# A change to a kernel

A Trainium2 kernel in raw Bass. Each change is traced through the code before it is run; then its result is given, and at the end why.

## The inputs

From the reference program:

~~~python
kernel_name = 'mk_decoder_preln_d1_seqx_r4_11f102'
~~~

The reference program's inputs, by name, type and shape:

~~~text
x: float32 [32, 256, 256]
ctx_1024: float32 [32, 256, 256]
L0_attn_ln1_w: float32 [256]
L0_attn_ln1_b: float32 [256]
L0_attn_ln2_w: float32 [256]
L0_attn_ln2_b: float32 [256]
L0_attn_att_tmk: float32 [1, 1, 256]
L0_attn_att_tmv: float32 [1, 1, 256]
L0_attn_att_tmr: float32 [1, 1, 256]
L0_attn_time_decay: float32 [256]
L0_attn_time_first: float32 [256]
L0_attn_Wk: float32 [256, 256]
L0_attn_Wv: float32 [256, 256]
L0_attn_Wr: float32 [256, 256]
L0_attn_Wo: float32 [256, 256]
L0_attn_ffn_tmk: float32 [1, 1, 256]
L0_attn_ffn_tmr: float32 [1, 1, 256]
L0_attn_Wkey: float32 [1024, 256]
L0_attn_Wrec: float32 [256, 256]
L0_attn_Wval: float32 [256, 1024]
L0_ffn_U1: float32 [256, 64]
L0_ffn_V1: float32 [64, 1024]
L0_ffn_b1: float32 [1024]
L0_ffn_U2: float32 [1024, 64]
L0_ffn_V2: float32 [64, 256]
L0_ffn_b2: float32 [256]
~~~

## The kernel

This version passes the check below. Parts that the changes do not touch are left out, as marked.

~~~python
from contextlib import ExitStack
import concourse.bass as bass
from concourse import mybir
ALU = mybir.AluOpType
ACT = mybir.ActivationFunctionType
AX = mybir.AxisListType
F32 = mybir.dt.float32
P = 128
C = 256
CH = C // P
T = 256
SEQ = 2
W = SEQ * T
TT = W // P
NH, HD = 16, 16
FF = 1024
FT = FF // P
# ... lines 18 to 24 left out
HB = 4
NB = NH // HB
# ... lines 27 to 32 stand in the diff
        parts.append(("rect", i, at))
        at += HB * (HB * i) * HD
    for r in range(HB):
        parts.append(("row", r, at))
        at += NB * (r + 1) * HD
    return parts, at
def value_parts():
    parts, at = [], 0
    for i in range(NB):
        keys = HB * (i + 1)
# ... lines 43 to 45 left out
def build(nc, x, ctx, vecs, b2, wk, wv, wr, wo, wkey, wrec, wval, u1, v1, u2, v2, out):
# ... lines 47 to 53 left out
    with ExitStack() as stack:
        def sb(name, shape):
            return stack.enter_context(nc.sbuf_tensor(name, shape, F32))
        def sem(name):
            return stack.enter_context(nc.semaphore(name))
        vec = sb("vec", [P, B1_AT + FT])
# ... lines 60 to 67 left out
        w_v2 = sb("w_v2", [P, C])
        ident = sb("ident", [P, P])
        decay = sb("decay", [P, CH])
        decay_row = sb("decay_row", [P, CH, T])
        ceil_col = sb("ceil_col", [P, CH])
# ... lines 73 to 75 left out
        def col(name, f):
            at = VECS.index(name) * CH + f
# ... lines 78 to 85 stand in the diff
        num = sb("num", [P, CH, W])
        x1 = [sb(f"x1_{p}", [P, TT, C]) for p in range(2)]
        n2 = sb("n2", [P, TT, C])
        n4 = n2
        gate_rec = sb("gate_rec", [P, TT, C])
        hidden = sb("hidden", [P, FT, W])
        x2 = [sb(f"x2_{p}", [P, TT, C]) for p in range(2)]
        q = sb("q", [P, TT, C])
        kv_ctx = [sb(f"kv_ctx{p}", [P, TT, C]) for p in range(2)]
        v_dh = sb("v_dh", [P, TT, HD, NH])
        prod = [sb(f"prod{s}", [P, max(S_SIZE, V_SIZE)]) for s in range(3)]
        score = sb("score", [P, TT * NH, NH])
# ... lines 98 to 113 stand in the diff
        bank = [psum[:, n, :] for n in range(8)]
        TR1_BANK = [2, 3]
        K_BANK = [0, 1]
# ... lines 117 to 119 left out
        TR2_BANK = [6, 7]
# ... lines 121 to 127 left out
        Y_BANK = [0, 1]
        x_added = sem("x_added")
# ... lines 130 to 145 stand in the diff
        xk2_done, xr2_done = sem("xk2_done"), sem("xr2_done")
        n4T_done = sem("n4T_done")
        k_mm, v_mm, r_mm = sem("k_mm"), sem("v_mm"), sem("r_mm")
        r_gate = sem("r_gate")
        pp_done, rise_done = sem("pp_done"), sem("rise_done")
        split_done, ceil_done = sem("split_done"), sem("ceil_done")
        e1_exp, e2_exp, rr_exp = sem("e1_exp"), sem("e2_exp"), sem("rr_exp")
        e2v_done, rv_done, num_done, den_done = sem("e2v_done"), sem("rv_done"), sem("num_done"), sem("den_done")
        aa_done, bb_done = sem("aa_done"), sem("bb_done")
        den_ln, den_inv = sem("den_ln"), sem("den_inv")
        gnum_done, rwkv_done = sem("gnum_done"), sem("rwkv_done")
        wo_mm, x1_done = sem("wo_mm"), sem("x1_done")
        rec_mm, key_mm, val_mm = sem("rec_mm"), sem("key_mm"), sem("val_mm")
        rec_gate, relu_done, square_done = sem("rec_gate"), sem("relu_done"), sem("square_done")
        gated_done, x2_done = sem("gated_done"), sem("x2_done")
        s_prod, v_prod, s_sum, v_sum = sem("s_prod"), sem("v_prod"), sem("s_sum"), sem("v_sum")
        top_done, shift_done, prob_done = sem("top_done"), sem("shift_done"), sem("prob_done")
        mass_done, inv_done, v_dh_done = sem("mass_done"), sem("inv_done"), sem("v_dh_done")
        o_norm, x3_done = sem("o_norm"), sem("x3_done")
        u1_mm, v1_mm, down_mm, v2_mm = sem("u1_mm"), sem("v1_mm"), sem("down_mm"), sem("v2_mm")
        pT_done, qT_done, gelu_done = sem("pT_done"), sem("qT_done"), sem("gelu_done")
        y_done = sem("y_done")
        block = stack.enter_context(nc.Block())
        def upto(g, per, k=None):
            return per * g + (per if k is None else k)
        def some(g):
            return not isinstance(g, int) or g > 0
        def drive(eng, fill, step, drain, enter=None):
# ... lines 174 to 179 left out
                step(i + 1, (LOOP[0] + 1) % 2, lambda lag: True)
            for i in range(LOOP[1], LAST):
# ... lines 182 to 189 stand in the diff
            return t[:, SEQ * f:SEQ * f + SEQ, 0:T]
        def pair(t, s):
            return t[:, 2 * s:2 * s + 2, :].rearrange("p t c -> p (t c)")
        x_g = x.rearrange("(g s) (h p) c -> g p (s h) c", s=SEQ, p=P)
        ctx_g = ctx.rearrange("(g s) (h p) c -> g p (s h) c", s=SEQ, p=P)
        out_g = out.rearrange("(g s) (h p) c -> g p (s h) c", s=SEQ, p=P)
        @block.sync
        def _(sp):
            sp.dma_start(vec[:, :], vecs).then_inc(vec_loaded, 16)
# ... lines 199 to 211 left out
            def load_x(g):
                if some(g):
                    sp.wait_ge(n1_done, upto(g - 1, 1))
                    sp.dma_start(x_in[:, :, :], x_g[g]).then_inc(x_loaded, 16)
            def load_ctx(g, par):
# ... lines 217 to 220 left out
                sp.dma_start(kv_ctx[par][:, :, :], ctx_g[g]).then_inc(ctx_loaded, 16)
            def store_out(g, par):
                sp.wait_ge(y_done, upto(g, 2))
                sp.dma_start(out_g[g], x3[par][:, :, :]).then_inc(out_stored, 16)
# ... lines 225 to 234 left out
        def _(pool):
# ... lines 236 to 239 left out
            pool.memset(score[:, :, :], MASKED * float(HD) ** 0.5)
# ... lines 241 to 248 stand in the diff
            pool.memset(eps_col[:, :], EPS).then_inc(const_done, 1)
            pool.wait_ge(const_done, 1)
            def score_products(g, par, t, slot):
                if t == 0:
                    pool.wait_ge(ctx_loaded, 16 * (g + 1))
                    pool.wait_ge(q_done, upto(g, 1))
                qh = q[:, t, :].rearrange("p (h d) -> p h d", h=NH)
                kh = kv_ctx[par][:, t, :].rearrange("p (h d) -> p h d", h=NH)
                qb = q[:, t, :].rearrange("p (b r d) -> p b r d", b=NB, r=HB)
                kb = kv_ctx[par][:, t, :].rearrange("p (b r d) -> p b r d", b=NB, r=HB)
                for kind, n, at in S_PARTS:
# ... lines 260 to 269 left out
                    ins = pool.tensor_tensor(o, a, b, ALU.mult)
                ins.then_inc(s_prod, 1)
# ... lines 272 to 280 left out
            def value_products(g, t, slot):
# ... lines 282 to 286 left out
                for n, keys, at in V_PARTS:
                    shape = [P, HB, HD, keys]
                    o = prod[slot][:, at:at + HB * HD * keys].rearrange("p (a d b) -> p a d b", a=HB, d=HD)
                    ins = pool.tensor_tensor(
                        o, ph[:, HB * n:HB * n + HB, 0:keys].unsqueeze(2).to_broadcast(shape),
                        vh[:, :, 0:keys].unsqueeze(1).to_broadcast(shape), ALU.mult)
                ins.then_inc(v_prod, 1)
            def add_x(g, par):
                pool.wait_ge(n2_done, upto(g, 1))
# ... lines 296 to 298 left out
                pool.dma_start(x1[par][:, :, :], x_g[g], accum_op=ALU.add).then_inc(x_added, 16)
# ... lines 300 to 367 left out
        def _(act):
# ... lines 369 to 374 left out
            act.wait_ge(vec_loaded, 16)
# ... lines 376 to 409 stand in the diff
                    act.wait_ge(x1_done, upto(g - 2, 2))
                normalise(1, g, n1[par], x_in, n1_done)
            def normalise_2(g, par):
                normalise(2, g, n2, x1[par], n2_done)
            def normalise_3(g, par):
                if some(g):
                    act.wait_ge(s_prod, upto(g - 1, 4))
# ... lines 417 to 454 stand in the diff
            def split_rise(g, f):
                act.wait_ge(rise_done, upto(g, 2, f + 1))
                if some(g):
                    act.wait_ge(bb_done, upto(g - 1, 2, f + 1))
                    act.wait_ge(e2v_done, upto(g - 1, 2, f + 1))
                act.activation(bank[K_BANK[f]], rr[:, f, :], ACT.Relu)
                act.activation(e2[:, f, :], rr[:, f, :], ACT.Relu, scale=-1.0).then_inc(split_done, 1)
            def below_ceiling(g, f):
                act.wait_ge(split_done, upto(g, 2, f + 1))
                act.activation(rr[:, f, :], rr[:, f, :], ACT.Relu, bias=ceil_col[:, f:f + 1], scale=-1.0)\
                    .then_inc(ceil_done, 1)
            def exp_e2(g, f):
                act.wait_ge(split_done, upto(g, 2, f + 1))
                act.activation(e2[:, f, :], e2[:, f, :], ACT.Exp, scale=-1.0).then_inc(e2_exp, 1)
            def exp_e1(g, f):
                act.wait_ge(split_done, upto(g, 2, f + 1))
                act.activation(bank[K_BANK[f]], bank[K_BANK[f]], ACT.Exp, scale=-1.0).then_inc(e1_exp, 1)
# ... lines 472 to 475 left out
            def ln_den(g, f):
                act.wait_ge(den_done, upto(g, 2, f + 1))
                act.activation(rr[:, f, :], rr[:, f, :], ACT.Ln, scale=2.0).then_inc(den_ln, 1)
            def inverse_den(g, f):
                act.wait_ge(den_ln, upto(g, 2, f + 1))
                act.activation(rr[:, f, :], rr[:, f, :], ACT.Exp, scale=-1.0).then_inc(den_inv, 1)
            def gate_of_rec(g, s):
# ... lines 483 to 485 left out
                act.activation(pair(gate_rec, s), bank[REC_BANK[s]], ACT.Tanh, scale=0.5).then_inc(rec_gate, 1)
            def relu(g, j):
                act.wait_ge(key_mm, upto(g, 8, j + 1))
                act.activation(hidden[:, j, :], bank[KEY_BANK[j]], ACT.Relu).then_inc(relu_done, 1)
# ... lines 490 to 492 left out
            def values_by_dim(g, par):
# ... lines 494 to 496 left out
                act.activation(v_dh[:, :, :, :], kv_ctx[par][:, :, :].rearrange("p t (h d) -> p t d h", h=NH),
                               ACT.Copy).then_inc(v_dh_done, 1)
# ... lines 499 to 503 left out
            def copy_n4T(g, f):
# ... lines 505 to 507 left out
                act.activation(n4T[:, f, :], bank[TR4_BANK[f]], ACT.Copy).then_inc(n4T_done, 1)
# ... lines 509 to 513 left out
            def both_halves(j):
                lo, hi = LOW_BANK[j // 2], HIGH_BANK[j // 2]
                at = (W // 2) * (j % 2)
# ... lines 517 to 520 left out
            def gelu(g, j):
                act.wait_ge(v1_mm, upto(g, 4, j // 2 + 1))
                act.activation(seqs(hidden, j), both_halves(j), ACT.Gelu_apprx_tanh,
                               bias=vec[:, B1_AT + j:B1_AT + j + 1]).then_inc(gelu_done, 1)
# ... lines 525 to 529 left out
            def step(i, p, on):
# ... lines 531 to 582 left out
                if on(3):
# ... lines 584 to 588 left out
                    square(i - 3, 5)
# ... lines 590 to 616 stand in the diff
                if on(2):
# ... lines 618 to 663 left out
                if on(4):
                    if on(3):
                        act.wait_ge(tr2_mm, upto(i - 3, 2))
# ... lines 667 to 689 left out
                if on(2):
                    if on(4):
                        act.wait_ge(tr4_mm, upto(i - 4, 2))
                    elif on(3):
                        act.wait_ge(tr2_mm, upto(i - 3, 2))
# ... lines 695 to 697 left out
                    gate_of_r(i - 1, 1)
# ... lines 699 to 717 stand in the diff
                        act.wait_ge(val_mm, upto(i - 3, 9, 2))
# ... lines 719 to 735 left out
                if on(4):
# ... lines 737 to 739 left out
                    elif on(5):
# ... lines 741 to 749 stand in the diff
                        act.wait_ge(val_mm, upto(i - 3, 9, 6))
# ... lines 751 to 783 left out
                if on(4):
# ... lines 785 to 791 stand in the diff
        def _(pe):
            pe.wait_ge(ident_done, 2)
            pe.wait_ge(const_done, 1)
            def feature_major(to, f, w, src, done):
                for fi in range(CH):
                    mm = pe.matmul(to[:, :], w[:, fi, P * f:P * f + P], src[:, fi, :],
                                   start=(fi == 0), stop=(fi == CH - 1))
                mm.then_inc(done, 1)
            def token_major(to, s, src, w, done):
# ... lines 801 to 805 left out
                mm.then_inc(done, 1)
            def transposes(to, f, src, done):
                for t in range(TT):
                    mm = pe.transpose(to[:, P * t:P * t + P], src[:, t, P * f:P * f + P], ident[:, :])
                mm.then_inc(done, 1)
            def transpose_1(g, par, f):
                pe.wait_ge(n1_done, upto(g, 1))
                transposes(bank[TR1_BANK[f]], f, n1[par], tr1_mm)
            def project_k(g, f):
                if not some(g):
                    pe.wait_ge(att_w_loaded, 16 * 3)
                pe.wait_ge(xk_done, upto(g, 2))
                feature_major(bank[K_BANK[f]], f, w_k, xk, k_mm)
            def project_v(g, f):
                pe.wait_ge(xv_done, upto(g, 2))
                feature_major(bank[V_BANK[f]], f, w_v, xv, v_mm)
            def project_r(g, f):
                pe.wait_ge(xr_done, upto(g, 2))
# ... lines 824 to 829 left out
            def transpose_2(g, f):
                pe.wait_ge(n2_done, upto(g, 1))
                transposes(bank[TR2_BANK[f]], f, n2, tr2_mm)
            def project_rec(g, s):
                pe.wait_ge(xr2_done, upto(g, 2))
                token_major(bank[REC_BANK[s]], s, xr, w_rec, rec_mm)
            def project_key(g, j):
                pe.wait_ge(xk2_done, upto(g, 2))
# ... lines 838 to 865 left out
            def project_v1(g, jj):
                pe.wait_ge(pT_done, upto(g, 1))
                for j in (2 * jj, 2 * jj + 1):
                    at = (W // 2) * (j % 2)
# ... lines 870 to 894 left out
            def step(i, p, on):
# ... lines 896 to 967 left out
                if on(1):
# ... lines 969 to 973 left out
                        pe.wait_ge(rv_done, upto(i - 2, 2))
# ... lines 975 to 981 stand in the diff
                    project_val_first(i - 3, 1)
# ... lines 983 to 989 left out
                if on(1):
# ... lines 991 to 995 left out
                        pe.wait_ge(gnum_done, upto(i - 2, 2, 1))
# ... lines 997 to 1003 stand in the diff
                    project_val_last(i - 3, 0)
# ... lines 1005 to 1019 left out
                if on(2):
                    if on(3):
                        pe.wait_ge(x2_done, upto(i - 3, 2, 1))
# ... lines 1023 to 1029 stand in the diff
                        pe.wait_ge(gelu_done, upto(i - 5, 8, 6))
                    elif on(2):
                        pe.wait_ge(rv_done, upto(i - 2, 2, 1))
                    project_v(i - 1, 0)
                if on(2):
                    if on(3):
                        pe.wait_ge(x2_done, upto(i - 3, 2))
# ... lines 1037 to 1043 stand in the diff
                        pe.wait_ge(gelu_done, upto(i - 5, 8, 6))
                    elif on(2):
# ... lines 1046 to 1091 left out
                if on(2):
                    if on(2):
                        pe.wait_ge(x1_done, upto(i - 2, 2, 1))
# ... lines 1095 to 1097 left out
                if on(4):
                    if on(1):
                        pe.wait_ge(rv_done, upto(i - 1, 2, 1))
                    elif on(3):
                        pe.wait_ge(relu_done, upto(i - 3, 8, 5))
                    elif on(5):
                        pe.wait_ge(gelu_done, upto(i - 5, 8, 6))
                    if on(4):
                        pe.wait_ge(pT_done, upto(i - 4, 1))
                    elif on(1):
                        pe.wait_ge(rv_done, upto(i - 1, 2))
                    elif on(3):
                        pe.wait_ge(relu_done, upto(i - 3, 8, 6))
                    elif on(5):
                        pe.wait_ge(gelu_done, upto(i - 5, 8, 6))
                    project_v1(i - 4, 0)
                if on(2):
                    if on(2):
                        pe.wait_ge(x1_done, upto(i - 2, 2))
# ... lines 1117 to 1223 left out
        def _(dve):
            dve.wait_ge(decay_exp, 1)
            dve.tensor_scalar(decay[:, :], decay[:, :], -1.0, None, ALU.mult).then_inc(decay_done, 1)
            dve.memset(decay_row[:, :, :], 1.0).then_inc(decay_done, 1)
            dve.wait_ge(decay_done, 2)
            for f in range(CH):
                dve.tensor_scalar(decay_row[:, f, :], decay_row[:, f, :], decay[:, f:f + 1], None, ALU.mult)\
                    .then_inc(decay_done, 1)
            dve.wait_ge(vec_loaded, 16)
            first = VECS.index("time_first") * CH
            dve.tensor_tensor(ceil_col[:, :], vec[:, first:first + CH], decay[:, :], ALU.add).then_inc(decay_done, 1)
            dve.wait_ge(decay_done, 5)
            dve.tensor_scalar(ceil_col[:, :], ceil_col[:, :], -1.0, GAP, ALU.mult, ALU.add).then_inc(decay_done, 1)
# ... lines 1237 to 1244 stand in the diff
                ins.then_inc(stats_read[n], 1)
# ... lines 1246 to 1278 stand in the diff
            def mean_2(g):
                mean_of(2, g, 2)
            def stats_3(g, par, s):
                dve.wait_ge(x2_done, upto(g, 2, s + 1))
                stats_of(3, x2[par], (2 * s, 2 * s + 1))
            def mean_3(g):
                mean_of(3, g, 2)
            def stats_4(g, par, s):
                dve.wait_ge(x3_done, upto(g, 2, s + 1))
# ... lines 1288 to 1313 stand in the diff
                    ins = dve.tensor_tensor_scan(pp[:, SEQ * f + s, 1:T + 1], decay_row[:, f, :],
                                                 bank[K_BANK[f]][:, T * s:T * s + T], START, ALU.add, ALU.max)
                ins.then_inc(pp_done, 1)
            def rise(g, f):
                dve.wait_ge(pp_done, upto(g, 2, f + 1))
                if some(g):
                    dve.wait_ge(rwkv_done, upto(g - 1, 2, f + 1))
                k = by_seq(K_BANK[f])
                dve.scalar_tensor_tensor(out=seqs(rr, f), in0=k, scalar=decay[:, f:f + 1],
                                         in1=before(pp, f), op0=ALU.subtract, op1=ALU.subtract)\
                    .then_inc(rise_done, 1)
            def weigh_token(g, f):
# ... lines 1326 to 1329 left out
                dve.tensor_tensor(num[:, f, :], e2[:, f, :], bank[V_BANK[f]], ALU.mult).then_inc(e2v_done, 1)
            def weigh_bonus(g, f):
# ... lines 1332 to 1334 left out
                dve.tensor_tensor(num[:, f, :], rr[:, f, :], bank[V_BANK[f]], ALU.mult).then_inc(rv_done, 1)
            def scan_bb(g, f):
# ... lines 1337 to 1340 left out
                for s in range(SEQ):
                    cols = slice(T * s, T * s + T)
                    ins = dve.tensor_tensor_scan(bb[:, SEQ * f + s, 1:T + 1], bank[K_BANK[f]][:, cols],
                                                 e2[:, f, cols], 0.0, ALU.mult, ALU.add)
                ins.then_inc(bb_done, 1)
            def scan_aa(g, f):
# ... lines 1347 to 1350 left out
                for s in range(SEQ):
                    cols = slice(T * s, T * s + T)
                    ins = dve.tensor_tensor_scan(aa[:, SEQ * f + s, 1:T + 1], bank[K_BANK[f]][:, cols],
                                                 num[:, f, cols], 0.0, ALU.mult, ALU.add)
                ins.then_inc(aa_done, 1)
            def gate_num(g, f):
                dve.wait_ge(r_gate, upto(g, 2, f + 1))
                dve.wait_ge(num_done, upto(g, 2, f + 1))
                dve.scalar_tensor_tensor(out=num[:, f, :], in0=bank[R_BANK[f]], scalar=1.0,
                                         in1=num[:, f, :], op0=ALU.add, op1=ALU.mult).then_inc(gnum_done, 1)
            def first_residual(g, par, s):
                dve.wait_ge(wo_mm, upto(g, 2, s + 1))
                dve.wait_ge(back_done, upto(g, 1))
                if some(g - 1):
                    dve.wait_ge(x2_done, upto(g - 2, 2, s + 1))
                for t in (2 * s, 2 * s + 1):
                    ins = dve.scalar_tensor_tensor(
# ... lines 1368 to 1370 left out
            def gate_values(g, s):
# ... lines 1372 to 1374 left out
                dve.scalar_tensor_tensor(out=b, in0=pair(gate_rec, s), scalar=1.0, in1=b,
                                         op0=ALU.add, op1=ALU.mult).then_inc(gated_done, 1)
            def second_residual(g, par, s):
                dve.wait_ge(gated_done, upto(g, 2, s + 1))
                dve.wait_ge(x_added, 16 * (g + 1))
                if some(g - 1):
                    dve.wait_ge(x3_done, upto(g - 2, 2, s + 1))
                dve.scalar_tensor_tensor(out=pair(x2[par], s), in0=bank[VAL_BANK[s]], scalar=0.5,
                                         in1=pair(x1[par], s), op0=ALU.mult, op1=ALU.add).then_inc(x2_done, 1)
# ... lines 1384 to 1388 left out
            def sum_scores(g, t, slot):
# ... lines 1390 to 1393 left out
                for kind, n, at in S_PARTS:
# ... lines 1395 to 1400 left out
                    src = prod[slot][:, at:at + m * k * HD].rearrange("p (a b d) -> p a b d", a=m, b=k)
                    ins = dve.tensor_reduce(o, src, AX.X, ALU.add)
                ins.then_inc(s_sum, 1)
            def top_scores(g, s):
# ... lines 1405 to 1408 left out
                dve.tensor_reduce(top[:, rows], score[:, rows, :], AX.X, ALU.max).then_inc(top_done, 1)
            def sum_mass(g, s):
                rows = slice(2 * NH * s, 2 * NH * s + 2 * NH)
                dve.wait_ge(prob_done, upto(g, 2, s + 1))
                dve.tensor_reduce(mass[:, rows], prob[:, rows, :], AX.X, ALU.add).then_inc(mass_done, 1)
            def inverse_mass(g, s):
                rows = slice(2 * NH * s, 2 * NH * s + 2 * NH)
                dve.wait_ge(mass_done, upto(g, 2, s + 1))
                dve.reciprocal(mass[:, rows], mass[:, rows]).then_inc(inv_done, 1)
            def sum_values(g, t, slot):
                dve.wait_ge(v_prod, upto(g, 4, t + 1))
                if t == 0 and some(g):
                    dve.wait_ge(x3_done, upto(g - 1, 2))
                if t == 2:
                    dve.wait_ge(x3_done, upto(g, 2, 1))
# ... lines 1424 to 1434 stand in the diff
                    .then_inc(o_norm, 1)
            def third_residual(g, par, s):
# ... lines 1437 to 1443 stand in the diff
                if s == 0 and some(g):
                    dve.wait_ge(out_stored, 16 * g)
                dve.tensor_tensor(pair(x3[par], s), bank[Y_BANK[s]], pair(x3[par], s), ALU.add).then_inc(y_done, 1)
            def step(i, p, on):
# ... lines 1448 to 1454 left out
                if on(4):
                    third_residual(i - 4, p, 0)
# ... lines 1457 to 1470 stand in the diff
                    scan_pp(i - 1, 0)
# ... lines 1472 to 1483 left out
                    mean_3(i - 3)
                if on(1):
                    scan_pp(i - 1, 1)
                if on(2):
                    first_residual(i - 2, p, 0)
                if on(1):
# ... lines 1490 to 1502 stand in the diff
                    stats_2(i - 2, p, 0)
# ... lines 1504 to 1526 left out
                if on(1):
# ... lines 1528 to 1547 stand in the diff
                    last_residual(i - 4, p, 1)
# ... lines 1549 to 1583 left out
~~~

## The check

Each version is built for the chip and then run in the instruction-level simulator with its race detector on. The run must end, and the outputs must be finite and agree with the reference within bounds. A version can fail by a data race, a semaphore race, a deadlock, NaN or inf, wrong values, a read of memory that it has not written, or a refusal by the build. The simulator fills memory that was never written with NaN and refuses most reads of bytes that still belong to an earlier tile.

## Change 1, to the kernel above

~~~diff
--- before.py
+++ after.py
@@ -27,6 +27,8 @@
 VECS = ["ln1_w", "ln1_b", "ln2_w", "ln2_b", "att_tmk", "att_tmv", "att_tmr", "time_decay",
         "time_first", "ffn_tmk", "ffn_tmr"]
 B1_AT = len(VECS) * CH
+MIXES = [("att_tmk", "ln1"), ("att_tmv", "ln1"), ("att_tmr", "ln1"), ("ffn_tmk", "ln2"), ("ffn_tmr", "ln2")]
+SUM_BANK = 5
 def score_parts():
     parts, at = [], 0
     for i in range(1, NB):
@@ -78,8 +80,8 @@
             return vec[:, at:at + 1]
         x_in = sb("x_in", [P, TT, C])
         n1 = [sb(f"n1_{p}", [P, TT, C]) for p in range(2)]
-        other = sb("other", [P, B1_AT])
-        h1, h2 = (sb(n, [P, CH * SEQ, T + 1]) for n in ("h1", "h2"))
+        now_w, before_w = (sb(n, [P, len(MIXES) * CH]) for n in ("now_w", "before_w"))
+        lone = sb("lone", [P, len(MIXES) * CH, SEQ])
         xk, xv, xr = (sb(n, [P, CH, W]) for n in ("xk", "xv", "xr"))
         pp, aa, bb = (sb(n, [P, CH * SEQ, T + 1]) for n in ("pp", "aa", "bb"))
         e2, rr = (sb(n, [P, CH, W]) for n in ("e2", "rr"))
@@ -98,16 +100,14 @@
         prob = sb("prob", [P, TT * NH, NH])
         top = sb("top", [P, TT * NH])
         mass = sb("mass", [P, TT * NH])
-        o_sum = sb("o_sum", [P, 2 * C])
         x3 = [sb(f"x3_{p}", [P, TT, C]) for p in range(2)]
         n4T = sb("n4T", [P, CH, W])
         pT, qT = (sb(n, [P, W // 2]) for n in ("pT", "qT"))
         stat = {n: sb(f"stat{n}", [P, TT, 6]) for n in (1, 2, 3, 4)}
-        mv = {n: sb(f"mv{n}", [P, TT, 2]) for n in (1, 2, 3, 4)}
+        mv = {n: sb(f"mv{n}", [P, TT, 3]) for n in (1, 2, 3, 4)}
         lnv = {n: sb(f"lnv{n}", [P, TT]) for n in (1, 2, 3, 4)}
-        rstd = {n: sb(f"rstd{n}", [P, TT]) for n in (1, 2, 3, 4)}
         shift = {n: sb(f"shift{n}", [P, TT]) for n in (1, 2, 3, 4)}
-        lnc, ln_ratio = sb("lnc", [P, TT]), sb("ln_ratio", [P, TT])
+        lnc, ratio = sb("lnc", [P, TT]), sb("ratio", [P, TT, 2])
         waited = sb("waited", [P, 4])
         back = [sb(f"back{p}", [P, TT]) for p in range(2)]
         psum = stack.enter_context(nc.psum_tensor("psum", [P, 8, 512], F32))
@@ -130,16 +130,16 @@
         x_loaded, ctx_loaded, out_stored = sem("x_loaded"), sem("ctx_loaded"), sem("out_stored")
         vec_loaded, att_w_loaded, rest_w_loaded = sem("vec_loaded"), sem("att_w_loaded"), sem("rest_w_loaded")
         ident_done, const_done, decay_exp, decay_done = sem("ident_done"), sem("const_done"), sem("decay_exp"), sem("decay_done")
-        other_done, pad_done = sem("other_done"), sem("pad_done")
+        coef_done, minus_done = sem("coef_done"), sem("minus_done")
         stats_read = {n: sem(f"stats_read{n}") for n in (1, 2, 3, 4)}
         mean_var = {n: sem(f"mean_var{n}") for n in (1, 2, 3, 4)}
         ln_done = {n: sem(f"ln_done{n}") for n in (1, 2, 3, 4)}
         rstd_done = {n: sem(f"rstd_done{n}") for n in (1, 2, 3, 4)}
         shift_ready = {n: sem(f"shift_ready{n}") for n in (1, 2, 3, 4)}
-        back_done = sem("back_done")
+        ratio_done, back_done = sem("ratio_done"), sem("back_done")
         n1_done, n2_done, q_done, n4_done = sem("n1_done"), sem("n2_done"), sem("q_done"), sem("n4_done")
+        normalised = {1: n1_done, 2: n2_done, 3: q_done, 4: n4_done}
         tr1_mm, tr2_mm, tr4_mm = sem("tr1_mm"), sem("tr2_mm"), sem("tr4_mm")
-        h1_done, h2_done = sem("h1_done"), sem("h2_done")
         ak_done, av_done, ar_done = sem("ak_done"), sem("av_done"), sem("ar_done")
         gk_done, gr_done = sem("gk_done"), sem("gr_done")
         xk_done, xv_done, xr_done = sem("xk_done"), sem("xv_done"), sem("xr_done")
@@ -182,8 +182,6 @@
                 drain(i, i % 2, lambda lag, i=i: 0 <= i - lag < NG)
         def seqs(t, f):
             return t[:, f, :].rearrange("p (s t) -> p s t", s=SEQ)
-        def now(t, f):
-            return t[:, SEQ * f:SEQ * f + SEQ, 1:T + 1]
         def by_seq(b):
             return psum[:, b, :].rearrange("p (s t) -> p s t", s=SEQ)
         def before(t, f):
@@ -241,8 +239,6 @@
             pool.memset(pp[:, :, 0:1], START)
             pool.memset(aa[:, :, 0:1], 0.0)
             pool.memset(bb[:, :, 0:1], 0.0)
-            pool.memset(h1[:, :, 0:1], 0.0)
-            pool.memset(h2[:, :, 0:1], 0.0)
             pool.memset(ones[:, :], 1.0)
             pool.memset(eps2_col[:, :], EPS * EPS)
             pool.memset(gap_col[:, :], GAP)
@@ -376,34 +372,32 @@
             at = VECS.index("time_decay") * CH
             act.activation(decay[:, :], vec[:, at:at + CH], ACT.Exp).then_inc(decay_exp, 1)
             act.wait_ge(const_done, 1)
+            act.wait_ge(coef_done, 2 * len(MIXES) + 1)
             def variance_ln(n, g):
                 act.wait_ge(mean_var[n], upto(g, 1))
                 act.activation(lnv[n][:, :], mv[n][:, :, 1], ACT.Ln, bias=eps_col[:, :]).then_inc(ln_done[n], 1)
             def rstd_of(n, g):
                 act.wait_ge(ln_done[n], upto(g, 1))
-                if some(g):
-                    act.wait_ge(shift_ready[n], upto(g - 1, 1))
-                act.activation(rstd[n][:, :], lnv[n][:, :], ACT.Exp, scale=-0.5).then_inc(rstd_done[n], 1)
+                act.activation(mv[n][:, :, 1], lnv[n][:, :], ACT.Exp, scale=-0.5).then_inc(rstd_done[n], 1)
             def both_ln(g):
                 act.wait_ge(mean_var[1], upto(g, 1))
-                if some(g):
-                    act.wait_ge(shift_ready[1], upto(g - 1, 1))
                 act.activation(lnv[1][:, :], mv[1][:, :, 1], ACT.Ln, bias=eps_col[:, :])
                 act.activation(lnc[:, :], mv[1][:, :, 1], ACT.Ln, bias=eps2_col[:, :], scale=1.0 + EPS)\
                     .then_inc(ln_done[1], 1)
             def both_rstd(g):
                 act.wait_ge(ln_done[1], upto(g, 1))
-                act.activation(rstd[1][:, :], lnc[:, :], ACT.Exp, scale=-0.5).then_inc(rstd_done[1], 1)
-            def scale_back(g, par):
-                act.wait_ge(shift_ready[1], upto(g, 1))
-                if some(g - 1):
-                    act.wait_ge(x1_done, upto(g - 2, 2))
-                act.activation(back[par][:, :], ln_ratio[:, :], ACT.Exp, scale=0.5).then_inc(back_done, 1)
+                act.activation(mv[1][:, :, 1], lnc[:, :], ACT.Exp, scale=-0.5).then_inc(rstd_done[1], 1)
+            def back_ratio(g):
+                act.wait_ge(ln_done[1], upto(g, 1))
+                if some(g):
+                    act.wait_ge(back_done, upto(g - 1, 1))
+                act.activation(ratio[:, :, 0], lnc[:, :], ACT.Exp, scale=0.5)
+                act.activation(ratio[:, :, 1], lnv[1][:, :], ACT.Exp, scale=-0.5).then_inc(ratio_done, 1)
             def normalise(n, g, dst, src, done):
                 act.wait_ge(shift_ready[n], upto(g, 1))
                 for t in range(TT):
                     ins = act.activation(dst[:, t, :], src[:, t, :], ACT.Identity,
-                                         bias=shift[n][:, t:t + 1], scale=rstd[n][:, t:t + 1])
+                                         bias=shift[n][:, t:t + 1], scale=mv[n][:, t, 1:2])
                 ins.then_inc(done, 1)
             def normalise_1(g, par):
                 if some(g - 1):
@@ -417,38 +411,28 @@
                 normalise(3, g, q, x2[par], q_done)
             def normalise_4(g, par):
                 normalise(4, g, n4, x3[par], n4_done)
-            def affine_1(g, f):
+            def share_before(dst, f, src, m):
+                if f == 0:
+                    act.activation(dst[:, :, :].rearrange("p c (s t) -> p c s t", s=SEQ)[:, :, :, 0],
+                                   lone[:, CH * m:CH * m + CH, :], ACT.Copy)
+                norm = MIXES[m][1]
+                return act.activation(seqs(dst, f)[:, :, 1:T], by_seq(src)[:, :, 0:T - 1], ACT.Identity,
+                                      bias=col(norm + "_b", f), scale=before_w[:, CH * m + f:CH * m + f + 1])
+            def att_before_k(g, f):
                 act.wait_ge(tr1_mm, upto(g, 2, f + 1))
-                if some(g):
-                    act.wait_ge(xk_done, upto(g - 1, 2, f + 1))
-                    act.wait_ge(xv_done, upto(g - 1, 2, f + 1))
-                    act.wait_ge(xr_done, upto(g - 1, 2, f + 1))
-                act.activation(now(h1, f), by_seq(TR1_BANK[f]), ACT.Identity,
-                               bias=col("ln1_b", f), scale=col("ln1_w", f)).then_inc(h1_done, 1)
-            def own_share(dst, f, src, name):
-                return act.activation(seqs(dst, f), now(src, f), ACT.Identity, scale=col(name, f))
-            def att_own_k(g, f):
-                act.wait_ge(h1_done, upto(g, 2, f + 1))
-                own_share(xk, f, h1, "att_tmk").then_inc(ak_done, 1)
-            def att_own_v(g, f):
-                act.wait_ge(h1_done, upto(g, 2, f + 1))
-                own_share(xv, f, h1, "att_tmv").then_inc(av_done, 1)
-            def att_own_r(g, f):
-                act.wait_ge(h1_done, upto(g, 2, f + 1))
-                own_share(xr, f, h1, "att_tmr").then_inc(ar_done, 1)
-            def affine_2(g, f):
+                share_before(xk, f, TR1_BANK[f], 0).then_inc(ak_done, 1)
+            def att_before_v(g, f):
+                act.wait_ge(tr1_mm, upto(g, 2, f + 1))
+                share_before(xv, f, TR1_BANK[f], 1).then_inc(av_done, 1)
+            def att_before_r(g, f):
+                act.wait_ge(tr1_mm, upto(g, 2, f + 1))
+                share_before(xr, f, TR1_BANK[f], 2).then_inc(ar_done, 1)
+            def ffn_before_k(g, f):
                 act.wait_ge(tr2_mm, upto(g, 2, f + 1))
-                if some(g):
-                    act.wait_ge(xk2_done, upto(g - 1, 2, f + 1))
-                    act.wait_ge(xr2_done, upto(g - 1, 2, f + 1))
-                act.activation(now(h2, f), by_seq(TR2_BANK[f]), ACT.Identity,
-                               bias=col("ln2_b", f), scale=col("ln2_w", f)).then_inc(h2_done, 1)
-            def ffn_own_k(g, f):
-                act.wait_ge(h2_done, upto(g, 2, f + 1))
-                own_share(xk, f, h2, "ffn_tmk").then_inc(gk_done, 1)
-            def ffn_own_r(g, f):
-                act.wait_ge(h2_done, upto(g, 2, f + 1))
-                own_share(xr, f, h2, "ffn_tmr").then_inc(gr_done, 1)
+                share_before(xk, f, TR2_BANK[f], 3).then_inc(gk_done, 1)
+            def ffn_before_r(g, f):
+                act.wait_ge(tr2_mm, upto(g, 2, f + 1))
+                share_before(xr, f, TR2_BANK[f], 4).then_inc(gr_done, 1)
             def gate_of_r(g, f):
                 act.wait_ge(r_mm, upto(g, 2, f + 1))
                 act.activation(bank[R_BANK[f]], bank[R_BANK[f]], ACT.Tanh, scale=0.5).then_inc(r_gate, 1)
@@ -590,27 +574,24 @@
                     square(i - 3, 6)
                     square(i - 3, 7)
                 if on(1):
-                    affine_1(i - 1, 0)
-                    affine_1(i - 1, 1)
-                if on(1):
                     if on(3):
                         act.wait_ge(key_mm, upto(i - 3, 8))
                     elif on(2):
                         act.wait_ge(k_mm, upto(i - 2, 2))
-                    att_own_k(i - 1, 0)
+                    att_before_k(i - 1, 0)
                 if on(1):
                     if on(2):
                         act.wait_ge(v_mm, upto(i - 2, 2))
-                    att_own_v(i - 1, 0)
+                    att_before_v(i - 1, 0)
                 if on(1):
                     if on(3):
                         act.wait_ge(rec_mm, upto(i - 3, 2))
                     elif on(2):
                         act.wait_ge(r_mm, upto(i - 2, 2))
-                    att_own_r(i - 1, 0)
-                    att_own_k(i - 1, 1)
-                    att_own_v(i - 1, 1)
-                    att_own_r(i - 1, 1)
+                    att_before_r(i - 1, 0)
+                    att_before_k(i - 1, 1)
+                    att_before_v(i - 1, 1)
+                    att_before_r(i - 1, 1)
                 if on(3):
                     use_table(GELU_SET)
                     gate_of_rec(i - 3, 1)
@@ -699,19 +680,17 @@
                 if on(4):
                     copy_pT(i - 4)
                 if on(2):
-                    affine_2(i - 2, 0)
-                if on(2):
                     if on(1):
                         act.wait_ge(k_mm, upto(i - 1, 2))
                     elif on(3):
                         act.wait_ge(key_mm, upto(i - 3, 8))
-                    ffn_own_k(i - 2, 0)
+                    ffn_before_k(i - 2, 0)
                 if on(2):
                     if on(1):
                         act.wait_ge(r_mm, upto(i - 1, 2))
                     elif on(3):
                         act.wait_ge(rec_mm, upto(i - 3, 2))
-                    ffn_own_r(i - 2, 0)
+                    ffn_before_r(i - 2, 0)
                 if on(4):
                     use_table(GELU_SET)
                     if on(3):
@@ -741,9 +720,8 @@
                         act.wait_ge(down_mm, upto(i - 5, 4, 2))
                     gelu(i - 4, 3)
                 if on(2):
-                    affine_2(i - 2, 1)
-                    ffn_own_k(i - 2, 1)
-                    ffn_own_r(i - 2, 1)
+                    ffn_before_k(i - 2, 1)
+                    ffn_before_r(i - 2, 1)
                 if on(4):
                     use_table(GELU_SET)
                     if on(3):
@@ -785,7 +763,7 @@
                     copy_qT(i - 4)
                 if on(0):
                     use_table(EXP_SET)
-                    scale_back(i, p)
+                    back_ratio(i)
                     normalise_1(i, p)
             drive(act, step, step, step, lambda: use_table(EXP_SET))
         @block.tensor
@@ -975,7 +953,8 @@
                     transpose_1(i - 1, 1 - p, 1)
                 if on(3):
                     if on(3):
-                        pe.wait_ge(h2_done, upto(i - 3, 2, 1))
+                        pe.wait_ge(xk2_done, upto(i - 3, 2, 1))
+                        pe.wait_ge(xr2_done, upto(i - 3, 2, 1))
                     elif on(4):
                         pe.wait_ge(x2_done, upto(i - 4, 2, 1))
                     project_val_first(i - 3, 0)
@@ -997,7 +976,8 @@
                     project_k(i - 1, 0)
                 if on(3):
                     if on(3):
-                        pe.wait_ge(h2_done, upto(i - 3, 2))
+                        pe.wait_ge(xk2_done, upto(i - 3, 2))
+                        pe.wait_ge(xr2_done, upto(i - 3, 2))
                     elif on(4):
                         pe.wait_ge(x2_done, upto(i - 4, 2))
                     project_val(i - 3, 2)
@@ -1023,7 +1003,9 @@
                     project_o(i - 2, 0)
                 if on(1):
                     if on(1):
-                        pe.wait_ge(h1_done, upto(i - 1, 2, 1))
+                        pe.wait_ge(xk_done, upto(i - 1, 2, 1))
+                        pe.wait_ge(xv_done, upto(i - 1, 2, 1))
+                        pe.wait_ge(xr_done, upto(i - 1, 2, 1))
                     elif on(3):
                         pe.wait_ge(relu_done, upto(i - 3, 8, 5))
                     elif on(5):
@@ -1037,7 +1019,9 @@
                     project_o(i - 2, 1)
                 if on(1):
                     if on(1):
-                        pe.wait_ge(h1_done, upto(i - 1, 2))
+                        pe.wait_ge(xk_done, upto(i - 1, 2))
+                        pe.wait_ge(xv_done, upto(i - 1, 2))
+                        pe.wait_ge(xr_done, upto(i - 1, 2))
                     elif on(3):
                         pe.wait_ge(relu_done, upto(i - 3, 8, 6))
                     elif on(5):
@@ -1237,8 +1221,23 @@
             dve.wait_ge(decay_done, 6)
             dve.wait_ge(const_done, 1)
             dve.wait_ge(vec_loaded, 16)
-            dve.tensor_scalar(other[:, :], vec[:, 0:B1_AT], -1.0, 1.0, ALU.mult, ALU.add).then_inc(other_done, 1)
-            dve.wait_ge(other_done, 1)
+            for n in (1, 2, 3, 4):
+                dve.memset(mv[n][:, :, 2:3], -1.0).then_inc(minus_done, 1)
+            def both_cols(name):
+                at = VECS.index(name) * CH
+                return vec[:, at:at + CH]
+            for m, (mix, norm) in enumerate(MIXES):
+                cols = slice(CH * m, CH * m + CH)
+                dve.tensor_tensor(now_w[:, cols], both_cols(mix), both_cols(norm + "_w"), ALU.mult).then_inc(coef_done, 1)
+                dve.tensor_tensor(lone[:, cols, :], both_cols(mix).unsqueeze(2).to_broadcast([P, CH, SEQ]),
+                                  both_cols(norm + "_b").unsqueeze(2).to_broadcast([P, CH, SEQ]), ALU.mult)\
+                    .then_inc(coef_done, 1)
+            dve.wait_ge(coef_done, 2 * len(MIXES))
+            for m, (mix, norm) in enumerate(MIXES):
+                cols = slice(CH * m, CH * m + CH)
+                ins = dve.tensor_tensor(before_w[:, cols], both_cols(norm + "_w"), now_w[:, cols], ALU.subtract)
+            ins.then_inc(coef_done, 1)
+            dve.wait_ge(minus_done, 4)
             def stats_of(n, src, tiles):
                 for t in tiles:
                     ins = dve.bn_stats(stat[n][:, t, :], src[:, t, :])
@@ -1246,33 +1245,32 @@
             def mean_of(n, g, parts=1):
                 dve.wait_ge(stats_read[n], upto(g, parts))
                 if some(g):
-                    dve.wait_ge(ln_done[n], upto(g - 1, 1))
+                    dve.wait_ge(normalised[n], upto(g - 1, 1))
                 dve.memset(waited[:, n - 1:n], 0.0)
                 for t in range(TT):
-                    ins = dve.bn_aggr(mv[n][:, t, :], stat[n][:, t, :])
+                    ins = dve.bn_aggr(mv[n][:, t, 0:2], stat[n][:, t, :])
                 ins.then_inc(mean_var[n], 1)
             def stats_1(g):
                 dve.wait_ge(x_loaded, 16 * (g + 1))
                 stats_of(1, x_in, range(TT))
             def mean_1(g):
                 mean_of(1, g)
-            def shift_of(n, g, done):
+            def shift_of(n, g):
                 dve.wait_ge(rstd_done[n], upto(g, 1))
-                if some(g):
-                    dve.wait_ge(done, upto(g - 1, 1))
-                return dve.scalar_tensor_tensor(out=shift[n][:, :], in0=mv[n][:, :, 0], scalar=-1.0,
-                                                in1=rstd[n][:, :], op0=ALU.mult, op1=ALU.mult)
+                dve.tensor_reduce(shift[n][:, :], mv[n][:, :, :], AX.X, ALU.mult).then_inc(shift_ready[n], 1)
             def shift_1(g):
-                if some(g):
-                    dve.wait_ge(back_done, upto(g - 1, 1))
-                shift_of(1, g, n1_done)
-                dve.tensor_tensor(ln_ratio[:, :], lnc[:, :], lnv[1][:, :], ALU.subtract).then_inc(shift_ready[1], 1)
+                shift_of(1, g)
             def shift_2(g):
-                shift_of(2, g, n2_done).then_inc(shift_ready[2], 1)
+                shift_of(2, g)
             def shift_3(g):
-                shift_of(3, g, q_done).then_inc(shift_ready[3], 1)
+                shift_of(3, g)
             def shift_4(g):
-                shift_of(4, g, n4_done).then_inc(shift_ready[4], 1)
+                shift_of(4, g)
+            def scale_back(g, par):
+                dve.wait_ge(ratio_done, upto(g, 1))
+                if some(g - 1):
+                    dve.wait_ge(x1_done, upto(g - 2, 2))
+                dve.tensor_reduce(back[par][:, :], ratio[:, :, :], AX.X, ALU.mult).then_inc(back_done, 1)
             def stats_2(g, par, s):
                 dve.wait_ge(x1_done, upto(g, 2, s + 1))
                 stats_of(2, x1[par], (2 * s, 2 * s + 1))
@@ -1288,26 +1286,31 @@
                 stats_of(4, x3[par], (2 * s, 2 * s + 1))
             def mean_4(g):
                 mean_of(4, g, 2)
-            def add_before(dst, f, src, name):
-                at = VECS.index(name) * CH + f
-                out = seqs(dst, f)
-                return dve.scalar_tensor_tensor(out=out, in0=before(src, f), scalar=other[:, at:at + 1],
-                                                in1=out, op0=ALU.mult, op1=ALU.add)
-            def att_before_k(g, f):
+            def add_now(dst, f, src, m):
+                return dve.scalar_tensor_tensor(out=dst[:, f, :], in0=bank[src], scalar=now_w[:, CH * m + f:CH * m + f + 1],
+                                                in1=dst[:, f, :], op0=ALU.mult, op1=ALU.add)
+            def att_shares(g, f):
                 dve.wait_ge(ak_done, upto(g, 2, f + 1))
-                add_before(xk, f, h1, "att_tmk").then_inc(xk_done, 1)
-            def att_before_v(g, f):
                 dve.wait_ge(av_done, upto(g, 2, f + 1))
-                add_before(xv, f, h1, "att_tmv").then_inc(xv_done, 1)
-            def att_before_r(g, f):
                 dve.wait_ge(ar_done, upto(g, 2, f + 1))
-                add_before(xr, f, h1, "att_tmr").then_inc(xr_done, 1)
-            def ffn_before_k(g, f):
+            def ffn_shares(g, f):
                 dve.wait_ge(gk_done, upto(g, 2, f + 1))
-                add_before(xk, f, h2, "ffn_tmk").then_inc(xk2_done, 1)
-            def ffn_before_r(g, f):
                 dve.wait_ge(gr_done, upto(g, 2, f + 1))
-                add_before(xr, f, h2, "ffn_tmr").then_inc(xr2_done, 1)
+            def att_now_k(g, f):
+                att_shares(g, f)
+                add_now(xk, f, TR1_BANK[f], 0).then_inc(xk_done, 1)
+            def att_now_v(g, f):
+                att_shares(g, f)
+                add_now(xv, f, TR1_BANK[f], 1).then_inc(xv_done, 1)
+            def att_now_r(g, f):
+                att_shares(g, f)
+                add_now(xr, f, TR1_BANK[f], 2).then_inc(xr_done, 1)
+            def ffn_now_k(g, f):
+                ffn_shares(g, f)
+                add_now(xk, f, TR2_BANK[f], 3).then_inc(xk2_done, 1)
+            def ffn_now_r(g, f):
+                ffn_shares(g, f)
+                add_now(xr, f, TR2_BANK[f], 4).then_inc(xr2_done, 1)
             def scan_pp(g, f):
                 dve.wait_ge(k_mm, upto(g, 2, f + 1))
                 for s in range(SEQ):
@@ -1424,11 +1427,11 @@
                 for n, keys, at in V_PARTS:
                     src = prod[slot][:, at:at + HB * HD * keys].rearrange("p (a b) -> p a b", b=keys)
                     row = C * (t % 2) + HB * HD * n
-                    ins = dve.tensor_reduce(o_sum[:, row:row + HB * HD], src, AX.X, ALU.add)
+                    ins = dve.tensor_reduce(bank[SUM_BANK][:, row:row + HB * HD], src, AX.X, ALU.add)
                 ins.then_inc(v_sum, 1)
             def over_mass(g, s):
                 rows = slice(2 * NH * s, 2 * NH * s + 2 * NH)
-                o = o_sum[:, :].rearrange("p (h d) -> p h d", d=HD)
+                o = bank[SUM_BANK].rearrange("p (h d) -> p h d", d=HD)
                 dve.wait_ge(v_sum, upto(g, 4, 2 * s + 2))
                 dve.wait_ge(inv_done, upto(g, 2, s + 1))
                 dve.tensor_tensor(o, o, mass[:, rows].unsqueeze(2).to_broadcast([P, 2 * NH, HD]), ALU.mult)\
@@ -1437,7 +1440,7 @@
                 dve.wait_ge(o_norm, upto(g, 2, s + 1))
                 if some(g - 1):
                     dve.wait_ge(out_stored, 16 * (g - 1))
-                dve.tensor_tensor(pair(x3[par], s), o_sum[:, :], pair(x2[par], s), ALU.add).then_inc(x3_done, 1)
+                dve.tensor_tensor(pair(x3[par], s), bank[SUM_BANK], pair(x2[par], s), ALU.add).then_inc(x3_done, 1)
             def last_residual(g, par, s):
                 dve.wait_ge(v2_mm, upto(g, 1))
                 dve.wait_ge(n4_done, upto(g, 1))
@@ -1457,14 +1460,14 @@
                     stats_4(i - 4, p, 0)
                     sum_values(i - 4, 2, 0)
                 if on(1):
-                    att_before_k(i - 1, 0)
-                    att_before_k(i - 1, 1)
-                    att_before_v(i - 1, 0)
+                    att_now_k(i - 1, 0)
+                    att_now_k(i - 1, 1)
+                    att_now_v(i - 1, 0)
                 if on(3):
                     gate_values(i - 3, 0)
                 if on(1):
-                    att_before_v(i - 1, 1)
-                    att_before_r(i - 1, 0)
+                    att_now_v(i - 1, 1)
+                    att_now_r(i - 1, 0)
                 if on(3):
                     second_residual(i - 3, 1 - p, 0)
                 if on(1):
@@ -1490,13 +1493,14 @@
                     rise(i - 1, 1)
                 if on(0):
                     shift_1(i)
+                    scale_back(i, p)
                 if on(3):
                     shift_3(i - 3)
                 if on(4):
                     third_residual(i - 4, p, 1)
                     stats_4(i - 4, p, 1)
                 if on(1):
-                    att_before_r(i - 1, 1)
+                    att_now_r(i - 1, 1)
                 if on(4):
                     mean_4(i - 4)
                 if on(2):
@@ -1528,20 +1532,20 @@
                     gate_num(i - 1, 0)
                     gate_num(i - 1, 1)
                 if on(2):
-                    ffn_before_k(i - 2, 0)
+                    ffn_now_k(i - 2, 0)
                 if on(3):
                     sum_scores(i - 3, 1, 1)
                     top_scores(i - 3, 0)
                 if on(2):
-                    ffn_before_k(i - 2, 1)
+                    ffn_now_k(i - 2, 1)
                 if on(3):
                     sum_scores(i - 3, 2, 2)
                 if on(2):
-                    ffn_before_r(i - 2, 0)
+                    ffn_now_r(i - 2, 0)
                 if on(4):
                     last_residual(i - 4, p, 0)
                 if on(2):
-                    ffn_before_r(i - 2, 1)
+                    ffn_now_r(i - 2, 1)
                 if on(3):
                     sum_scores(i - 3, 3, 0)
                 if on(4):
~~~

### Trace

1. The hunks, in order.
- Constants: adds `MIXES` (5 pairs) and `SUM_BANK = 5`.
- Buffers: `other`, `h1`, `h2`, `o_sum`, `rstd`, `ln_ratio` go. `now_w`, `before_w` [P,10], `lone` [P,10,2] and `ratio` [P,4,2] come, and `mv` grows to width 3.
- Semaphores: `coef_done`, `minus_done`, `ratio_done` come, with the alias dict `normalised`. `other_done`, `pad_done`, `h1_done`, `h2_done` go.
- Pool: the h1/h2 pad memsets go.
- ACT helpers: rstd goes into `mv[..,1]`. `back_ratio` replaces `scale_back`. `share_before` reads PSUM TR1/TR2 directly.
- ACT step: affine calls go, and the final block calls `back_ratio(i)`.
- PE: `h1_done`/`h2_done` waits become xk/xv/xr and xk2/xr2 waits.
- DVE setup: coefficients and the -1 columns. `shift_of` becomes a multiply reduction, and `scale_back` moves to DVE. `add_now` reads PSUM in place of h1/h2.
- DVE attention sums go to bank 5.
- DVE step: renamed calls, and `scale_back(i, p)` after `shift_1(i)`.

2. Setup counts. The first coefficient loop increments `coef_done` 2*5 = 10 times, and the second loop once at its end, giving 11. ACT waits `2 * len(MIXES) + 1` = 11. DVE needs `decay_exp`, which ACT raises before that wait, and `const_done` and `vec_loaded` come from elsewhere. `minus_done` gets 4 increments and `dve.wait_ge(minus_done, 4)` matches. The new setup waits form no cycle.

3. Is the arithmetic of the mix the same? With h = w*n + b, the value mix*h_now + (1-mix)*h_before equals mix*w*n_now + (w - mix*w)*n_before + b for t >= 1. At t = 0 it equals mix*w*n_now + mix*b. `now_w`, `before_w`, the bias `col(norm + "_b", f)` and `lone` give exactly those. The column-0 copy covers both f at f = 0, and the 1:T writes cover the rest, so all W columns exist before `add_now`. That closes it.

4. Does the column-0 copy, which touches f = 1 as well, overrun a reader of xk? Before `att_before_k(i - 1, 0)` stands `act.wait_ge(key_mm, upto(i - 3, 8))` or `k_mm` with 2, meaning both halves. Before `ffn_before_k(i - 2, 0)` stands `k_mm, upto(i - 1, 2)`. All matmuls over both halves are complete, so this is ordered.

5. `mv` sharing. `mean_of(n, g)` overwrites columns 0:2, and ACT reads column 1 as scale in `normalise(g-1)`. `dve.wait_ge(normalised[n], upto(g - 1, 1))` covers that read, and it also covers the old `shift` values. The product (mean, rstd, -1) is -mean*rstd, the former shift. The new inputs are SBUF fp32 for VectorE. The Trainium skill does not list which operations a reduction accepts.

6. Where does `ratio` come from, and when? Only one instruction raises its semaphore:
`act.activation(ratio[:, :, 1], lnv[1][:, :], ACT.Exp, scale=-0.5).then_inc(ratio_done, 1)` in `back_ratio`. Its call is the last block of the ACT step:
`if on(0): use_table(EXP_SET); back_ratio(i); normalise_1(i, p)`, followed directly by `drive(act, step, step, step, ...)`.
Omitted lines are unchanged, so none of them can call this new name.

The consumer is on DVE: `dve.wait_ge(ratio_done, upto(g, 1))` in `scale_back`. It is called in the middle of the DVE step, after `rise(i - 1, 1)` and `shift_1(i)`, and before `att_now_r(i - 1, 1)`, `stats_2(i - 2, p, 0)` and both `gate_num` calls.

Before the change, DVE waited in this place only for `rstd_done[1]`, a different and separately placed ACT instruction. The end-of-step work ran on ACT and waited for DVE. The direction is now reversed.

7. Trip i = 0. on(0) holds and on(1) does not. ACT has no lag-1 work, so it reaches `back_ratio(0)` once `ln_done[1]` is 1. `ratio_done` becomes 1, `scale_back(0)` needs 1, and `back_done` becomes 1. No block here.

8. Trip i = 1, with on(0) and on(1) both true.
- DVE reaches `scale_back(1, 1)` and needs `ratio_done >= upto(1, 1)` = 2.
- ACT must run `back_ratio(1)` for that. Earlier in the same ACT step stands `gate_of_r(i - 1, 1)`, that is `gate_of_r(0, 1)`, with `act.wait_ge(r_mm, upto(g, 2, f + 1))` = 2.
- PE raises `r_mm` in `project_r(0, f)`, which starts with `pe.wait_ge(xr_done, upto(g, 2))` = 2.
- `xr_done` reaches 2 only by `add_now(xr, f, TR1_BANK[f], 2).then_inc(xr_done, 1)` in `att_now_r(0, 1)`.
- `att_now_r(i - 1, 1)` stands after `scale_back(i, p)` in the DVE step.

The DVE sequencer is at the wait for 2 and never issues `att_now_r(0, 1)`. Values at rest are `ratio_done` = 1, `xr_done` = 1, and `r_mm` below 2.

9. Could another increment break this? `xr_done` counts two per group. For group 0 they are `att_now_r(0, 0)`, before the block, and `att_now_r(0, 1)`, after it. Feedforward work uses `xr2_done`, a different semaphore. An engine's stream stops at its own wait, so a later DVE instruction cannot slip past. The cycle closes.

10. The same shape recurs in later trips. At i = 2, ACT's `ffn_before_k(0, 0)` waits for `tr2_mm`, which needs `n2_done`, hence `shift_2(0)`. That needs `mean_2(0)` and so `stats_2(0, p, 0)`, which DVE places after `scale_back(2, p)`. This is a second independent cycle in any trip with on(0) and on(2).

11. The remaining places, briefly. Both projection users of PE's replacement waits rest on DVE's final reads of the TR banks. `ffn_shares` and `att_shares` keep the two engines' reads of one bank apart for each f. Whether bank 5 for the sums has other users stands in omitted lines, so it stays undecided. Its first use is `sum_values` of group 0, at lag 4 in the printed `sum_values(i - 4, 2, 0)`, with the omitted calls of uncertain lag. Attention on group 0 needs x2, which depends on receptance and output projections that trip 1 never delivers.

12. Weighing. The cycle DVE `scale_back(1)` -> ACT `back_ratio(1)` behind `gate_of_r(0, 1)` -> PE `project_r(0)` -> DVE `att_now_r(0, 1)` holds on every schedule and is met in trip i = 1. Any hazard on bank 5 lies behind it. The forecast is a deadlock.

Verdict before the run: it deadlocks (chance of passing: 3 in 100).

### Result

The version deadlocked.

~~~text
DeadlockException: Deadlock detected!
simulate(): machine quiescent with 10 timeline(s) still parked — deadlock:
  Core 0: ACT waits for PE, PE waits for DVE, DVE waits for ACT.
  The program has branches, so an instruction said to be still to come may never run.
  Core 0: ACT is stuck at I-1229 (Activation, kernel.py:438): r_mm (Sem155) is 0 and must be >= 1. PE I-3409 (Matmult, kernel.py:775) would add 1, but comes 5 instructions after I-3402, where PE is stuck; 19 more instructions would add to it.
  Core 0: PE is stuck at I-3402 (EventSemaphore, just before kernel.py:775): xr_done (Sem149) is 1 and must be >= 2. DVE I-5973 (TensorScalarPtr, kernel.py:1290) would add 1, but comes 2 instructions after I-5969, where DVE is stuck; 18 more instructions would add to it.
  Core 0: DVE is stuck at I-5969 (TensorReduce, kernel.py:1273): ratio_done (Sem133) is 1 and must be >= 2. ACT I-1236 (Activation, kernel.py:395) would add 1, but comes 5 instructions after I-1229, where ACT is stuck; 8 more instructions would add to it.
  Core 0: SP is stuck at I-74 (DMACopy, kernel.py:213): n1_done (Sem135) is 1 and must be >= 2. ACT I-1241 (Activation, kernel.py:399) would add 1, but comes 9 instr
~~~

## Trying a fix

Step 8 found this cycle: DVE's `ratio_done` 1 of 2 is `scale_back(1, 1)`, ACT's `r_mm` 0 of 1 is `gate_of_r(0, 0)`, PE's `xr_done` 1 of 2 needs `att_now_r(0, 1)`. The repair consumes each ratio one trip later, still before `first_residual`, leaving ACT's order untouched.

~~~diff
--- before.py
+++ after.py
@@ -1494,5 +1494,6 @@
                 if on(0):
                     shift_1(i)
-                    scale_back(i, p)
+                if on(1):
+                    scale_back(i - 1, 1 - p)
                 if on(3):
                     shift_3(i - 3)
~~~

By that place `att_now_k(i - 1, 0)` has already waited for ACT work issued after `back_ratio(i - 1)`, so the delayed wait adds no cycle. Parity `1 - p` matches group i - 1; its first reader comes in the next trip, and the drain trip with `on(1)` serves the last group. `back_ratio(i)` gets its `back_done` in time. What remains is chiefly bank 5 and PE's earlier `xr_done` wait, whose surroundings are partly left out. Chance of passing: 84 in 100.

The patched version passed the check.

The run confirms that delaying the consumer by one trip breaks the ring, though it was not run on a chip. It cures the fault: `scale_back` stays on DVE, with no buffer and no added wait. It gives up `back` in the trip that makes its ratio; with one `ratio` buffer, `back_ratio(i)` still waits for `scale_back(i - 1, 1 - p)`, which DVE now reaches in that same trip.

## Why change 1 failed

Each stream stops at its own wait, so a consumer may wait only for work that can finish without anything that the waiting stream issues later, whether the need is direct or runs through other engines. The rule comes from the code and the message. A chip would hang too; the Trainium skill's page on debugging hangs names unsatisfiable semaphore waits as a cause.

Before the change, `scale_back` ran on ACT at the step's end, and DVE needed that group's `back_done` no sooner than the next trip, in `shift_1`.

The trace in hindsight. The forecast was right, and step 8 decided it.

Step 6 is false in "DVE waited in this place only for `rstd_done[1]`". The old `shift_1` also waited for `back_done` and `n1_done`, both at `upto(g - 1, 1)`. Those were for the previous group, so the conclusion stands.



Step 10's second cycle was never reached; moving `scale_back` removes it as well. Step 5's open doubt is settled for build and simulator, since the multiply reduction ran. Step 11's doubt about bank 5 is settled for the check: the patched version keeps `SUM_BANK = 5` and passed.

To carry over. When a change adds a wait of one engine for another, as by moving a computation between them, place the new wait and its increment in each engine's step order and follow what the producer still needs from the waiting engine, beginning with the first trip where two groups overlap. When the consumer is then delayed by trips, recheck the buffer count and the reuse wait.
